# A change to a kernel

A Trainium2 kernel in raw Bass. Each change is traced through the code before it is run; then its result is given, and at the end why.

## The inputs

From the reference program:

~~~python
kernel_name = 'mk_hybrid_d1_jaxref_r8_6378d1'
~~~

The reference program's inputs, by name, type and shape:

~~~text
L0_attn_a_x: float32 [2, 1024, 512]
L0_attn_a_bv_q: float32 [4, 128]
L0_attn_a_bv_k: float32 [4, 128]
L0_attn_a_bv_v: float32 [4, 128]
L0_attn_b_Wqkv: float32 [512, 544]
L0_attn_b_Wo: float32 [512, 512]
L0_ffn_weight: float32 [512, 512]
L0_ffn_bias: float32 [512]
L0_ffn_gate_w: float32 [8, 512]
L0_ffn_in_channel_scale: float32 [8, 512]
L0_ffn_out_channel_scale: float32 [8, 512]
~~~

## The kernel

This version passes the check below. Parts that the changes do not touch are left out, as marked.

~~~python
from contextlib import ExitStack
import numpy as np
import concourse.bass as bass
import concourse.mybir as mybir
F32 = mybir.dt.float32
F32R = mybir.dt.float32r
BF16 = mybir.dt.bfloat16
ALU = mybir.AluOpType
ACT = mybir.ActivationFunctionType
AX = mybir.AxisListType
B, T, D = 2, 1024, 512
P = 128
NT = T // P
KT = D // P
CH = 512
NC = T // CH
TPC = CH // P
HA = 4
HB, DH = 32, 16
HP = P // 2
G = HB // 2
GQ = 4
QR = 32
E = 8
EPS = 1e-5
NEG = -1e30
R_SLOPE, R_OFF, R_MAX = 3 * DH, 3 * DH + 2, 3 * DH + 4
R_VALUE = R_SLOPE
NFIX = HP - R_SLOPE
NQS = 3
RS = 64
NPAIR = 3
NPB = 6
WORK = 2 * HA * T + 4 * TPC * CH + KT * CH
NKST = sum(2 * P * (a + 1) for a in range(NT // 2))
LEAD = 4
RATE_PERIOD = 4
MAX_RATE = 3
MOVE_BEHIND = 4
FIRST = 0
TAIL_AT = 52
KEYS_AT = 3
GROUP_ORDER = ("exp", "max", "pv", "exp", "max")
LAG = 2
def plan():
    units, events, count = [], [], {"act": 0, "dve": 0}
    def unit(who, kind, *args):
        count[who] += 1
        units.append(dict(kind=kind, args=args, who=who, order=count[who], k=len(units), slot=len(units) % NPAIR))
        events.append(("unit", units[-1]))
    def step(kind, *args):
        events.append((kind,) + args)
    def norm(b, l, c, stats=TPC):
        for t in range(TPC * (c + 1) - stats, TPC * (c + 1)):
            step("stats", b, l, t)
        step("norm", b, l, c)
    def turn(b, l, c):
        for t in range(TPC * c, TPC * (c + 1), 2):
            unit("act", "turn", b, l, t)
    def outs(b, f, *tiles):
        for t in tiles:
            unit("dve", "out", b, f, t)
            if f == 1 and t % 2 == 1:
                step("store", b, t - 1)
    def head(b):
        norm(b, 0, 0)
        turn(b, 0, 0)
        step("qT", b, 0)
    def sigs(b, m):
        for i in range(0, TPC * (m // HA + 1), 2):
            unit("act", "sig", b, m, i)
    def attn_a(b, first, last, *between):
        between = list(between)
        for m in range(first, last):
            c = m // HA
            for i in range(0, TPC * (c + 1), 2):
                unit("act", "sig", b, m, i)
                if between:
                    between.pop(0)()
            if m >= 1:
                step("weigh", b, m - 1)
    head(0)
    step("va", 0, 0)
    attn_a(0, 0, 1)
    norm(0, 0, 1)
    step("va", 0, 1)
    attn_a(0, 1, 2)
    unit("dve", "small", 0)
    step("channel_scales")
    step("sign")
    for b in range(B):
        if b == 0:
            attn_a(b, 2, 3)
            attn_a(b, 3, HA)
        else:
            step("weigh", b, 2)
            norm(b, 0, 1)
            step("va", b, 1)
        turn(b, 0, 1)
        step("qT", b, 1)
        if b == 0:
            unit("dve", "wT", 0, 0)
            unit("dve", "wT", 0, 1)
            step("halves")
        attn_a(b, HA, HA + 1)
        norm(b, 1, 0)
        attn_a(b, HA + 1, HA + 2)
        turn(b, 1, 0)
        unit("dve", "logits", b, 0, 0)
        attn_a(b, HA + 2, HA + 3, lambda: step("soft", b, 0, 0), lambda: unit("act", "rT", b, 0, 0),
               lambda: unit("dve", "ins", b, 0, 0, 0), lambda: unit("dve", "ins", b, 0, 0, 1))
        attn_a(b, HA + 3, NC * HA, *[lambda t=t: outs(b, 0, t) for t in range(TPC)])
        norm(b, 2, 0)
        step("weigh", b, NC * HA - 1)
        norm(b, 1, 1)
        turn(b, 2, 0)
        unit("dve", "q", b, 0, 0)
        turn(b, 1, 1)
        unit("dve", "logits", b, 0, 1)
        unit("dve", "q", b, 0, 1)
        step("soft", b, 0, 1)
        unit("act", "rT", b, 0, 1)
        unit("dve", "ins", b, 0, 1, 0)
        unit("dve", "ins", b, 0, 1, 1)
        unit("dve", "q", b, 0, 2)
        unit("dve", "q", b, 0, 3)
        step("stack", b, 0)
        step("stack", b, 1)
        outs(b, 0, *range(TPC, NT))
        norm(b, 2, 1)
        unit("act", "k", b, 0)
        unit("act", "v", b, 0)
        first, rest = softmax_events()
        def softmax(e):
            if e[0] == "unit":
                unit("act" if e[1] == "exp" else "dve", e[1], b, *e[2:])
                if e[1] == "mt" and e[2] == 1:
                    step("stack", b, 2)
                if e[1] == "mt" and e[2] == MOVE_BEHIND:
                    step("stack", b, 3)
            else:
                step(e[0], b, *e[1:])
        def some(n):
            for e in first[:n]:
                softmax(e)
            del first[:n]
        turn(b, 2, 1)
        for k in range(KT):
            unit("dve", "q", b, 1, k)
            some(FIRST)
        unit("act", "k", b, 1)
        some(FIRST)
        unit("act", "v", b, 1)
        some(len(first))
        tail = [lambda: norm(b, 3, 0), lambda: turn(b, 3, 0), lambda: unit("dve", "logits", b, 1, 0),
                lambda: step("soft", b, 1, 0), lambda: step("stats", b, 3, TPC),
                lambda: unit("act", "rT", b, 1, 0),
                lambda: unit("dve", "ins", b, 1, 0, 0), lambda: unit("dve", "ins", b, 1, 0, 1),
                lambda: outs(b, 1, 0), lambda: outs(b, 1, 1),
                lambda: step("stats", b, 3, TPC + 1), lambda: outs(b, 1, 2), lambda: outs(b, 1, 3)]
        if b + 1 < B:
            tail += [lambda: None, lambda: norm(b + 1, 0, 0), lambda: None,
                     lambda: turn(b + 1, 0, 0), lambda: step("qT", b + 1, 0)]
        group = 0
        for e in rest:
            softmax(e)
            if e[0] == "pv":
                group += 1
                if group > TAIL_AT and tail:
                    tail.pop(0)()
            if e == ("unit", "ot", NT - 1, 1) and b + 1 < B:
                assert not tail
                step("va", b + 1, 0)
                attn_a(b + 1, 0, 1)
        assert not tail
        norm(b, 3, 1, TPC - 2)
        if b + 1 < B:
            attn_a(b + 1, 1, 2)
        turn(b, 3, 1)
        unit("dve", "logits", b, 1, 1)
        step("soft", b, 1, 1)
        if b + 1 < B:
            sigs(b + 1, 2)
        unit("act", "rT", b, 1, 1)
        unit("dve", "ins", b, 1, 1, 0)
        unit("dve", "ins", b, 1, 1, 1)
        if b + 1 < B:
            step("weigh", b + 1, 1)
            sigs(b + 1, 3)
        outs(b, 1, *range(TPC, NT))
    return units, events
def softmax_events():
    groups = [(qt, half, kt) for qt in range(NT) for half in range(2) for kt in range(qt + 1)]
    extra = [[] for _ in groups]
    at, room_left = len(groups), 0
    first = []
    for qt in reversed(range(NT)):
        start = qt * (qt + 1) - LEAD
        if at > start:
            at, room_left = start, MAX_RATE
        us = [("mt", qt)] + [("max", qt, c, g) for c in reversed(range(qt // TPC + 1)) for g in reversed(range(G))]
        for u in us:
            if room_left == 0:
                at, room_left = at - 1, MAX_RATE - (at % RATE_PERIOD == 0)
            (extra[at] if at >= 0 else first).insert(0, ("unit",) + u)
            if u[0] == "max":
                room_left -= 1
    ev = []
    waiting = []
    for n, (qt, half, kt) in enumerate(groups):
        ahead = extra[n]
        waiting.append((qt, half, kt))
        exps = [("unit", "exp", qt, half, kt, gp) for gp in range(2)]
        for what in GROUP_ORDER:
            if what == "exp":
                ev.append(exps.pop(0))
            elif what == "max" and ahead:
                ev.append(ahead.pop(0))
            elif what == "pv" and len(waiting) > LAG:
                q2, h2, k2 = waiting.pop(0)
                ev.append(("pv", q2, h2, k2))
                ev += after(q2, h2, k2)
        ev += ahead
    for q2, h2, k2 in waiting:
        ev.append(("pv", q2, h2, k2))
        ev += after(q2, h2, k2)
    return first, put_off(ev)
def after(qt, half, kt):
    if kt < qt:
        return []
    return [("late", 1, ("unit", "ot", qt, half))] + ([("late", 2, ("unit", "tt", qt)), ("late", 3, ("unit", "wo", qt))] if half == 1 else [])
def put_off(ev):
    out, late = [], []
    for e in ev:
# ... lines 235 to 237 left out
        out.append(e)
        if e[0] == "pv":
            for x in late:
                x[0] -= 1
# ... lines 242 to 244 left out
def build(nc, x_in, bv_q, bv_k, bv_v, wqkv_in, wo_in, w_in, bias_in, gate_in, ics_in, ocs_in, cq_in, ramp_in, out):
    units, events = plan()
    with ExitStack() as ctx:
        def sb(name, shape, dt=F32):
            return ctx.enter_context(nc.sbuf_tensor(name, shape, dt))
        def psum(name, shape, dt=F32):
            return ctx.enter_context(nc.psum_tensor(name, shape, dt))
        def sem(name):
            return ctx.enter_context(nc.semaphore(name))
# ... lines 254 to 257 left out
        with nc.sbuf_tensor("xn", [P, NT, D], F32) as xn:
            pass
        qT_hi = sb("qT_hi", [P, NC, KT, CH], F32R)
        with nc.sbuf_tensor("work", [P, WORK], F32) as work:
            pass
        with nc.sbuf_tensor("before_early", [P, WORK - KT * CH], F32):
            with nc.sbuf_tensor("q_early", [P, KT, CH], F32R) as q_early:
# ... lines 265 to 268 left out
        with nc.sbuf_tensor("signs", [P, 2, KT, D], F32) as signs:
# ... lines 270 to 273 left out
        wk = sb("wk", [P, KT, 2, HP])
        wo = sb("wo", [P, KT, D])
        wT = sb("wT", [P, KT, D], F32R)
        narrow = sb("narrow", [P, T + 2 * D], F32R)
        rT = narrow[0:RS, 0:T]
        scales = narrow[0:RS, T:T + 2 * D].rearrange("r (a n) -> r a n", a=2)
        gateT = sb("gateT", [P, KT, E])
# ... lines 281 to 312 left out
        NQS_WORDS = G * 2 * P
        assert NQS_WORDS == HA * T == 2 * TPC * CH
        def area(at, *shape):
            n = int(np.prod(shape))
            names = "abcd"[:len(shape)]
            v = work[:, at:at + n]
            if len(shape) > 1:
                v = v.rearrange(f"p ({' '.join(names)}) -> p {' '.join(names)}", **dict(zip(names[1:], shape[1:])))
            return v
# ... lines 322 to 328 left out
        wraw, wsg = signs[:, 0, :, :], signs[:, 1, :, :]
        at = 2 * NQS_WORDS
        bv, hard, bsg, bdf, bnd = (area(at + 3 * P * i, 3, P)[0:HA] for i in range(5))
        at += 15 * P
        qks = area(at, P)[0:HA]
        sel = area(at + P, HA, P)[0:HA]
        at = 2 * NQS_WORDS + 2 * TPC * CH - 2 * D
        gate = area(at, D)[0:E]
        bias1 = area(at + D, D)[0:1]
        scale_raw = area(TPC * CH, 2, D)[0:RS]
        scale_lo = area(TPC * CH + 2 * D, 2, D)[0:RS]
# ... lines 340 to 343 left out
        otS = xnT[:, 0:2, CH:T]
        attT = xnT[:, 2, CH:T]
        att = xnT[:, 3, CH:T]
        pair = [psum(f"pair{i}", [P, 2, CH]) for i in range(NPAIR)]
        aux = [psum(f"aux{i}", [P, CH]) for i in range(2)]
# ... lines 349 to 365 left out
        filled = sem("filled")
        act_took = sem("act_took")
        dve_took = sem("dve_took")
# ... lines 369 to 396 left out
        pv_done = sem("pv_done")
        ot_ready = sem("ot_ready")
        rec_ready = sem("rec_ready")
        block = ctx.enter_context(nc.Block())
        def took_at(u):
            return took[u["who"]], u["order"]
        unit_of = {(u["kind"],) + u["args"]: u for u in units}
        def turned(b, l, t):
            return took_at(unit_of["turn", b, l, t - t % 2])
        def norm_T(l, c):
            return xnT_early if (l, c) == (1, 0) else xnT[:, :, c * CH:(c + 1) * CH]
        norm_order = {e[1:]: n for n, e in enumerate(e for e in events if e[0] == "norm")}
        stats_order = {e[1:]: n for n, e in enumerate(e for e in events if e[0] == "stats")}
        def normed(b, l, t):
            return norm_order[b, l, t // TPC] * TPC + t % TPC + 1
        def ffn_index(b, f, c):
            return (2 * b + f) * NC + c
        def tile_index(b, f, t):
            return (2 * b + f) * NT + t
        def last_max(b, qt):
            return unit_of["max", b, qt, qt // TPC, G - 1]
        def last_exp(b, qt):
            return unit_of["exp", b, qt, 1, qt, 1]
        exp_list = {b: [u for u in units if u["kind"] == "exp" and u["args"][0] == b] for b in range(B)}
        exp_index = {u["k"]: n for b in range(B) for n, u in enumerate(exp_list[b])}
        PV_PER = sum(2 * (q + 1) for q in range(NT))
        MASKS = TPC
        def pv_index(b, qt, half, kt):
            return b * PV_PER + qt * (qt + 1) + half * (qt + 1) + kt
        def diag_widths(c, i):
            return max(i * P - c * CH, 0)
        @block.sync
        def _(eng):
            xv = x_in.rearrange("b (t p) d -> b p t d", p=P)
            ov = out.rearrange("b (t p) d -> b p t d", p=P)
            def move_stack(b, a):
                if b == 0 and a == 0:
                    eng.wait_ge(cq_ready, 1)
                eng.wait_ge(*took_at(unit_of["q", b, a // 2, KT - 1]))
                if a >= NQS:
                    eng.wait_ge(filled, last_exp(b, 2 * (a - NQS) + 1)["k"] + 1)
                for j in range(2):
                    r = j * HP + R_SLOPE
                    for i in range(2):
                        at = (2 * i + j) * NFIX
                        eng.dma_start(qs_words[r:r + NFIX, a % NQS, :, i * P:(i + 1) * P],
                                      cq[at:at + NFIX, :, :].bitcast(F32)).then_inc(stack_moved[a], 16)
                lo = a % 2 * 2 * P
                for hh in range(8):
# ... lines 446 to 453 left out
            for e in events:
                if e[0] == "stack":
                    move_stack(*e[1:])
                elif e[0] == "store":
# ... lines 458 to 460 left out
                    if b + 1 < B:
                        eng.wait_ge(stored[t // 2], 16 * (b + 1))
                        eng.dma_start(x[:, t:t + 2, :], xv[b + 1, :, t:t + 2, :]).then_inc(x_loaded[t // 2], 16)
                elif e[0] == "unit" and e[1]["kind"] == "mt":
                    b, qt = e[1]["args"]
                    eng.wait_ge(*took_at(e[1]))
# ... lines 467 to 474 left out
        def _(eng):
# ... lines 476 to 498 left out
            def pad_weights():
                eng.wait_ge(big_loaded, 16 * 11)
                for j in range(2):
                    for part in range(3):
                        eng.tensor_copy(wk[:, :, j, part * DH:(part + 1) * DH], wqkv[:, :, HB * DH:HB * DH + DH]
                                        ).then_inc(pads_ready, 1)
                eng.tensor_copy(wk[:, :, 0, R_VALUE:HP], wqkv[:, :, HB * DH + DH:]).then_inc(pads_ready, 1)
            def after_norm(b, l, c):
                n = norm_order[b, l, c]
                mine = slice(TPC * c, TPC * (c + 1))
                eng.wait_ge(ln_var, n + 1)
                eng.tensor_tensor(rstd[:, mine], ve[:, mine], neghalf[:, mine], ALU.pow).then_inc(ln_rstd, 1)
                for t in range(TPC):
                    tile = TPC * c + t
                    if l in (1, 3):
                        eng.wait_ge(bias_copied, 1)
                        eng.wait_ge(xn_ready, normed(b, l, tile))
                        eng.tensor_tensor(x[:, tile, :], x[:, tile, :], bias_bc[:, :], ALU.add).then_inc(biased, 1)
            def stage_a_values(b, c):
                eng.wait_ge(setup_out, 2)
                if b > 0 and c == 0:
                    eng.wait_ge(pv_done, b * PV_PER)
                for t in range(TPC * c, TPC * (c + 1)):
                    eng.wait_ge(xn_ready, normed(b, 0, t))
                    eng.tensor_tensor(va[:, t, :], xn[:, t, :], vbc[:, :], ALU.mult).then_inc(va_ready, 1)
            def mask(u):
                b, m, i0 = u["args"]
                c = m // HA
                for i in (i0, i0 + 1):
                    if i >= TPC * c:
                        w = diag_widths(c, i)
                        blk = aw[m % 2][:, i, w:w + P]
                        eng.wait_ge(*took_at(u))
                        eng.affine_select(out=blk, in_=blk, compare_op=ALU.is_ge, fill=0.0, base=0,
                                          pattern=[[1, P]], channel_multiplier=-1).then_inc(aw_masked, 1)
            def stack_keys(b, c):
                eng.wait_ge(keys_step, 5 * (b * NC + c + 1))
                eng.wait_ge(biased, NT * (2 * b + 1))
                for a in (2 * c, 2 * c + 1):
                    n_k = 2 * P * (a + 1)
                    for j in range(2):
                        r = j * HP
                        eng.tensor_tensor(kst[a][r:r + HP, j, :], keys[r:r + HP, 0:n_k], ramp[r:r + HP, T - n_k:T],
                                          ALU.add).then_inc(kst_ready, 1)
                eng.wait_ge(kst_ready, b * NT + (c + 1) * NT // 2)
            for e in events:
# ... lines 545 to 550 left out
                elif e[0] == "halves":
                    eng.wait_ge(*took_at(unit_of["wT", 0, 1]))
                    eng.wait_ge(aw_masked, MASKS * HA)
                    eng.memset(kst_all[HP:P, 0, :].bitcast(F32), 0.0).then_inc(halves_zeroed, 1)
                    eng.wait_ge(halves_zeroed, 1)
                    eng.memset(kst_all[0:HP, 1, :].bitcast(F32), 0.0).then_inc(halves_zeroed, 1)
                    eng.wait_ge(halves_zeroed, 2)
                elif e[0] == "unit" and e[1]["kind"] == "sig":
                    mask(e[1])
                elif e[0] == "unit" and e[1]["kind"] == "k":
                    stack_keys(*e[1]["args"])
        @block.scalar
        def _(eng):
# ... lines 564 to 572 left out
            eng.dma_start(cq_raw, cq_in).then_inc(cq_loaded, 16)
            eng.dma_start(wraw, w_in.rearrange("(o p) h -> p o h", p=P)).then_inc(w_in_sem, 16)
            for kt in range(KT):
                for half in range(2):
                    w = wqkv[:, kt, 0:HB * DH].rearrange("p (m h n) -> p m h n", m=KT, h=2)
                    eng.dma_start(w[:, :, half, :],
                                  wqkv_in[kt * P:(kt + 1) * P, half * D // 2:(half + 1) * D // 2]
                                  .rearrange("p (m n) -> p m n", m=KT)).then_inc(big_loaded, 16)
            eng.dma_start(wqkv[:, :, HB * DH:], wqkv_in.rearrange("(k p) n -> p k n", p=P)[:, :, HB * DH:]
                          ).then_inc(big_loaded, 16)
            eng.dma_start(wo[:, :, :], wo_in.rearrange("(k p) n -> p k n", p=P)).then_inc(big_loaded, 16)
            eng.dma_start(ramp[:, :], ramp_in).then_inc(big_loaded, 16)
            for e in events:
                if e[0] == "sign":
                    eng.wait_ge(w_in_sem, 16)
                    eng.activation(wsg, wraw, ACT.Sign).then_inc(sign_ready, 1)
                if e[0] == "soft":
                    _, b, f, c = e
                    mine = slice(TPC * c, TPC * (c + 1))
                    eng.wait_ge(*took_at(unit_of["logits", b, f, c]))
                    eng.activation(lexp[:, mine, :], lsub[:, mine, :], ACT.Exp).then_inc(exp_ready, 1)
                if e[0] != "unit":
                    continue
                u = e[1]
                kind, args, bank = u["kind"], u["args"], pair[u["slot"]]
                if kind in ("turn", "sig", "rT", "out", "q", "k", "v", "exp"):
                    eng.wait_ge(filled, u["k"] + 1)
                if kind == "turn":
                    _, l, t = args
                    at = t % TPC * P
                    eng.activation(norm_T(l, t // TPC)[:, :, at:at + 2 * P], bank[:, :, :].rearrange("p a (b q) -> p (a b) q", b=2),
                                   ACT.Copy).then_inc(act_took, 1)
                elif kind == "sig":
                    b, m, i = args
                    c = m // HA
                    if m >= 2 and i == 0:
                        eng.wait_ge(av_done, b * HA * NC + m - 1)
                    if i + 1 < TPC * c:
                        eng.activation(aw[m % 2][:, i:i + 2, :], bank[:, :, :], ACT.Sigmoid).then_inc(act_took, 1)
                    else:
                        w0, w1 = diag_widths(c, i), diag_widths(c, i + 1)
                        eng.activation(aw[m % 2][:, i, w0:CH], bank[:, 0, w0:CH], ACT.Sigmoid)
                        eng.activation(aw[m % 2][:, i + 1, w1:CH], bank[:, 1, w1:CH], ACT.Sigmoid).then_inc(act_took, 1)
                elif kind == "rT":
                    c = args[2]
                    eng.activation(rT[:, c * CH:(c + 1) * CH], bank[0:RS, 0, :], ACT.Copy).then_inc(act_took, 1)
                elif kind == "ins":
                    b, f, c, kp = args
                    eng.wait_ge(*took_at(u))
                    if c >= 1 and kp == 0:
                        eng.wait_ge(filled, unit_of["out", b, f, TPC * c - 1]["k"] + 1)
                    eng.activation(h_hi[:, 2 * kp:2 * kp + 2, :], hf[c][:, kp, :, :], ACT.Copy).then_inc(hi_ready, 1)
                elif kind == "out":
                    b, f, t = args
                    if t % TPC >= 2:
                        eng.wait_ge(xf_added, tile_index(b, f, t - 2) + 1)
                    eng.activation(osb[f][t // TPC][:, t % 2, :], bank[:, 1, :], ACT.Copy).then_inc(os_ready, 1)
                elif kind == "q":
                    b, c, k = args
                    eng.activation(qT_hi[:, c, k, :], bank[:, 0, :], ACT.Copy).then_inc(qT_split, 1)
                elif kind == "k":
                    b, c = args
                    if c > 0:
                        eng.wait_ge(filled, unit_of["v", b, c - 1]["k"] + 1)
                        eng.wait_ge(keys_step, 5 * (b * NC + c - 1) + 1)
                    eng.activation(kv, bank[:, 0, :], ACT.Copy).then_inc(act_took, 1)
                elif kind == "v":
                    b, c = args
                    eng.activation(vb[:, TPC * c:TPC * (c + 1), 0:DH],
                                   bank[:, 0, :].rearrange("p (t d) -> p t d", d=P)[:, :, R_VALUE:R_VALUE + DH],
                                   ACT.Copy).then_inc(act_took, 1)
                elif kind == "exp":
                    b, n = args[0], exp_index[u["k"]]
                    if n == KEYS_AT:
                        eng.wait_ge(kst_ready, (b + 1) * NT)
                    if n in (NPB - 2, NPB - 1):
                        eng.wait_ge(stack_moved[0], 16 * 28 * (b + 1))
                        eng.wait_ge(stack_moved[1], 16 * 28 * (b + 1))
                    if n >= NPB:
                        _, qt, half, kt, _ = exp_list[b][n - NPB]["args"]
                        eng.wait_ge(pv_done, pv_index(b, qt, half, kt) + 1)
                    eng.activation(pb[:, n % NPB, :, :], bank[:, :, :], ACT.Exp).then_inc(act_took, 1)
        @block.tensor
        def _(eng):
            def room(u):
                if u["k"] >= NPAIR:
                    eng.wait_ge(*took_at(units[u["k"] - NPAIR]))
            eng.wait_ge(const_ready, 11)
            eng.wait_ge(bind_step, 7)
            eng.transpose(aux[0][:, 0:HA], qks[:, :], ident[0:HA, 0:HA]).then_inc(setup_pe, 1)
            for h in range(HA):
                mm = eng.matmul(aux[1][:, h * P:(h + 1) * P], sel[:, h, :], bnd[:, 2, :], start=True, stop=True)
            mm.then_inc(setup_pe, 1)
            def weigh(b, m):
                c, h = divmod(m, HA)
                n = b * HA * NC + m
                eng.wait_ge(*took_at(unit_of["sig", b, m, TPC * (c + 1) - 2]))
                eng.wait_ge(aw_masked, MASKS * (n + 1))
                eng.wait_ge(va_ready, NT * b + TPC * (c + 1))
                if m >= 2:
                    eng.wait_ge(xa_added, n - 1)
                elif b > 0:
                    eng.wait_ge(ot_ready, 2 * NT * b)
                for t in range(TPC * c, TPC * c + TPC):
                    lo = (t - TPC * c) * P
                    for i in range(t + 1):
                        mm = eng.matmul(aux[n % 2][:, lo:lo + P], aw[m % 2][:, i, lo:lo + P],
                                        va[:, i, h * P:(h + 1) * P], start=(i == 0), stop=(i == t))
                mm.then_inc(av_done, 1)
            def pv(b, qt, half, kt):
                if kt == 0 and qt * 2 + half >= 2:
                    eng.wait_ge(ot_ready, (b * NT + qt) * 2 + half - 1)
                for gp in range(2):
                    u = unit_of["exp", b, qt, half, kt, gp]
                    eng.wait_ge(*took_at(u))
                    for i in range(2):
                        j = 2 * gp + i
                        mm = eng.matmul(aux[half][j * QR:(j + 1) * QR, :], vb[:, kt, :],
                                        pb[:, exp_index[u["k"]] % NPB, i, :], start=(kt == 0), stop=(kt == qt),
                                        tile_position=(0, j * QR))
                mm.then_inc(pv_done, 1)
            for e in events:
                if e[0] == "weigh":
                    weigh(*e[1:])
                if e[0] == "pv":
                    pv(*e[1:])
                if e[0] != "unit":
                    continue
# ... lines 701 to 703 left out
                room(u)
                if kind == "small":
                    eng.wait_ge(small_loaded, 32)
                    eng.matmul(bank[:, 0, :], ones1[:, :], bias1[:, :], start=True, stop=True)
                    for kt in range(KT):
                        mm = eng.transpose(bank[:, 1, kt * E:(kt + 1) * E], gate[:, kt * P:(kt + 1) * P],
                                           ident[0:E, 0:E])
                elif kind == "wT":
                    _, kp = args
                    eng.wait_ge(sign_ready, 1)
                    for kt in (2 * kp, 2 * kp + 1):
                        for o in range(KT):
                            mm = eng.transpose(bank[:, kt % 2, o * P:(o + 1) * P], wsg[:, o, kt * P:(kt + 1) * P],
                                               ident[:, :])
                elif kind == "turn":
                    _, l, t0 = args
                    for t in (t0, t0 + 1):
                        eng.wait_ge(xn_ready, normed(b, l, t))
                        for kt in range(KT):
                            at = (kt % 2 * 2 + t - t0) * P
                            mm = eng.transpose(bank[:, kt // 2, at:at + P], xn[:, t, kt * P:(kt + 1) * P], ident[:, :])
                elif kind == "sig":
                    _, m, i0 = args
                    c, h = divmod(m, HA)
                    eng.wait_ge(qT_ready, (b * NC + c) * HA + h + 1)
                    for i in (i0, i0 + 1):
                        w = diag_widths(c, i)
                        mm = eng.matmul(bank[:, i - i0, w:CH], xnT[:, h, i * P:(i + 1) * P],
                                        qT[:, h, c * CH + w:(c + 1) * CH], start=True, stop=True)
                elif kind == "logits":
                    _, f, c = args
                    for t in range(TPC):
                        tile = TPC * c + t
                        eng.wait_ge(*turned(b, 2 * f + 1, tile))
                        for kt in range(KT):
                            mm = eng.matmul(bank[:, 0, t * E:(t + 1) * E], norm_T(2 * f + 1, c)[:, kt, t * P:(t + 1) * P],
                                            gateT[:, kt, :], start=(kt == 0), stop=(kt == KT - 1))
                elif kind == "rT":
                    _, f, c = args
                    eng.wait_ge(soft_step, 6 * ffn_index(b, f, c) + 6)
                    for t in range(TPC):
                        mm = eng.transpose(bank[0:RS, 0, t * P:(t + 1) * P], rstk[:, TPC * c + t, :], ident[:, :])
                elif kind == "ins":
                    _, f, c, kp = args
                    eng.wait_ge(*took_at(unit_of["rT", b, f, c]))
                    for i in range(2):
                        k = 2 * kp + i
                        mm = eng.matmul(bank[:, i, :], scales[:, 0, k * P:(k + 1) * P], rT[:, c * CH:(c + 1) * CH],
                                        start=True, stop=True)
                elif kind == "out":
                    _, f, t = args
                    eng.wait_ge(lo_ready, 2 * ffn_index(b, f, t // TPC) + 2)
                    eng.matmul(bank[:, 1, :], rT[:, t * P:(t + 1) * P], scales[:, 1, :], start=True, stop=True)
                    parts = [(h, kt) for h in (h_hi, h_lo) for kt in range(KT)]
                    for m, (h, kt) in enumerate(parts):
                        mm = eng.matmul(bank[:, 0, :], h[:, kt, t % TPC * P:(t % TPC + 1) * P], wT[:, kt, :],
                                        start=(m == 0), stop=(m == len(parts) - 1))
                elif kind == "q":
# ... lines 762 to 772 left out
                elif kind == "v":
                    _, c = args
                    eng.wait_ge(*took_at(unit_of["k", b, c]))
                    for t in range(TPC):
                        mm = eng.transpose(bank[:, 0, t * P:(t + 1) * P], kv[:, t * P:(t + 1) * P], ident[:, :])
                elif kind == "max":
                    _, qt, c, g = args
                    w = min(CH, (qt + 1) * P - c * CH)
# ... lines 781 to 790 left out
                elif kind == "mt":
# ... lines 792 to 796 left out
                    mm = eng.transpose(bank[0:HB, 0, 0:P], nmx[:, qt % 2, :], ident[:, :])
                elif kind == "exp":
                    _, qt, half, kt, gp = args
                    g = (2 * half + gp) * GQ
                    eng.wait_ge(max_moved[qt % 2], 16 * 4 * ((b * NT + qt) // 2 + 1))
                    eng.wait_ge(*took_at(unit_of["v", b, NC - 1]))
                    for i in range(2):
                        mm = eng.matmul(bank[:, i, :], kst[qt // 2][:, i, kt * P:(kt + 1) * P],
                                        qs[:, qt // 2 % NQS, g:g + GQ, qt % 2 * P:(qt % 2 + 1) * P],
                                        start=True, stop=kt < qt)
                    if kt == qt:
                        for i in range(2):
                            mm = eng.matmul(bank[:, i, :], identb[:, :],
                                            negtriT[:, :].unsqueeze(1).to_broadcast([P, GQ, P]),
                                            start=False, stop=True)
                elif kind == "ot":
                    _, qt, half = args
                    eng.wait_ge(ot_ready, (b * NT + qt) * 2 + half + 1)
                    for g in range(GQ):
                        mm = eng.transpose(bank[:, 0, g * P:(g + 1) * P], otS[:, half, g * P:(g + 1) * P], ident[:, :])
                elif kind == "tt":
                    _, qt = args
                    eng.wait_ge(*took_at(unit_of["ot", b, qt, 1]))
                    for kt in range(KT):
                        mm = eng.transpose(bank[:, 0, kt * P:(kt + 1) * P], att[:, kt * P:(kt + 1) * P], ident[:, :])
                elif kind == "wo":
                    _, qt = args
                    eng.wait_ge(*took_at(unit_of["tt", b, qt]))
                    for kt in range(KT):
                        mm = eng.matmul(bank[:, 0, :], attT[:, kt * P:(kt + 1) * P], wo[:, kt, :],
                                        start=(kt == 0), stop=(kt == KT - 1))
                mm.then_inc(filled, 1)
        @block.vector
        def _(eng):
# ... lines 831 to 846 left out
            eng.wait_ge(setup_pe, 1)
            eng.tensor_copy(wqk[:, :], aux[0][:, 0:HA]).then_inc(setup_out, 1)
            eng.wait_ge(setup_pe, 2)
            eng.tensor_copy(vbc[:, :], aux[1][:, :]).then_inc(setup_out, 1)
            eng.wait_ge(const_ready, 11)
            eng.tensor_reduce(key_scale[:, 1:2], ident[:, R_VALUE:HP], AX.X, ALU.add).then_inc(key_scale_step, 1)
# ... lines 853 to 855 left out
            def channel_scales():
                eng.wait_ge(scales_loaded, 128)
                eng.tensor_copy(scales[:, :, :], scale_raw).then_inc(scales_step, 1)
                eng.wait_ge(cq_loaded, 16)
                eng.tensor_copy(cq[:, :, :], cq_raw).then_inc(cq_ready, 1)
                eng.wait_ge(scales_step, 1)
                eng.tensor_tensor(scale_lo[QR:RS], scale_raw[QR:RS], scales[QR:RS, :, :].bitcast(F32), ALU.subtract
                                  ).then_inc(scales_step, 1)
                eng.wait_ge(scales_step, 2)
                eng.tensor_copy(scales[QR:RS, :, :], scale_lo[QR:RS]).then_inc(scales_step, 1)
            def tile_ready(b, l, t):
                if l == 0:
                    eng.wait_ge(x_loaded[t // 2], 16 * (b + 1))
                elif l == 1:
                    eng.wait_ge(xa_added, b * HA * NC + HA * (t // TPC + 1))
                elif l == 2:
                    eng.wait_ge(xf_added, tile_index(b, 0, t) + 1)
                else:
                    eng.wait_ge(*took_at(unit_of["wo", b, t]))
            def norm(b, l, c):
                n = norm_order[b, l, c]
                tiles = range(TPC * c, TPC * (c + 1))
                mine = slice(TPC * c, TPC * (c + 1))
                for t in tiles:
                    eng.wait_ge(ln_stats, stats_order[b, l, t] + 1)
                    eng.bn_aggr(mv[:, t, :], st[:, t, :]).then_inc(ln_aggr, 1)
                eng.wait_ge(ln_aggr, (n + 1) * TPC)
                eng.tensor_scalar(ve[:, mine], mv[:, mine, 1], EPS, None, ALU.add).then_inc(ln_var, 1)
                if l == 3:
                    for a in (2 * c, 2 * c + 1):
                        eng.wait_ge(stack_moved[a], 16 * 28 * (b + 1))
                eng.wait_ge(ln_rstd, n + 1)
                for t in tiles:
                    eng.tensor_scalar(xn[:, t, :], x[:, t, :], mv[:, t, 0:1], rstd[:, t:t + 1],
                                      ALU.subtract, ALU.mult).then_inc(xn_ready, 1)
            def route(b, f, c):
                n = ffn_index(b, f, c)
                mine = slice(TPC * c, TPC * (c + 1))
                eng.wait_ge(exp_ready, n + 1)
                eng.tensor_reduce(lsum[:, mine], lexp[:, mine, :], AX.X, ALU.add).then_inc(soft_step, 1)
                eng.wait_ge(soft_step, 6 * n + 2)
                eng.reciprocal(lrec[:, mine], lsum[:, mine]).then_inc(soft_step, 1)
                eng.wait_ge(soft_step, 6 * n + 3)
                eng.tensor_tensor(rt[:, mine, :], lexp[:, mine, :],
                                  lrec[:, mine].unsqueeze(2).to_broadcast([P, TPC, E]), ALU.mult).then_inc(soft_step, 1)
                eng.wait_ge(soft_step, 6 * n + 4)
                eng.tensor_copy(rt_hi[:, mine, :], rt[:, mine, :]).then_inc(rt_split, 1)
                eng.wait_ge(rt_split, n + 1)
                places = rstk[:, mine, :].rearrange("p t (a e) -> p t a e", a=2)
                both = [P, TPC, 2, E]
                hi = rt_hi[:, mine, :].bitcast(F32).unsqueeze(2).to_broadcast(both)
                eng.tensor_copy(places[:, :, :, 0:E], hi).then_inc(soft_step, 1)
                eng.tensor_tensor(places[:, :, :, E:2 * E], rt[:, mine, :].unsqueeze(2).to_broadcast(both), hi,
                                  ALU.subtract).then_inc(soft_step, 1)
            for e in events:
# ... lines 911 to 913 left out
                    _, b, l, t = e
                    tile_ready(b, l, t)
                    eng.bn_stats(st[:, t, :], x[:, t, :]).then_inc(ln_stats, 1)
                elif e[0] == "norm":
                    norm(*e[1:])
                elif e[0] == "qT":
                    _, b, c = e
                    eng.wait_ge(*turned(b, 0, TPC * c + TPC - 1))
                    for h in range(HA):
                        eng.tensor_scalar(qT[:, h, c * CH:(c + 1) * CH], xnT[:, h, c * CH:(c + 1) * CH],
                                          wqk[:, h:h + 1], None, ALU.mult).then_inc(qT_ready, 1)
                elif e[0] == "weigh":
                    _, b, m = e
                    c, h = divmod(m, HA)
                    n = b * HA * NC + m
                    xs = x[:, TPC * c:TPC * c + TPC, h * P:(h + 1) * P]
                    eng.wait_ge(av_done, n + 1)
                    eng.tensor_tensor(xs, aux[n % 2][:, :].rearrange("p (t q) -> p t q", q=P), xs, ALU.add
                                      ).then_inc(xa_added, 1)
                elif e[0] == "soft":
                    route(*e[1:])
                elif e[0] == "pv":
                    _, b, qt, half, kt = e
                    if kt == qt:
                        eng.wait_ge(pv_done, pv_index(b, qt, half, kt) + 1)
                        if qt > 0:
                            eng.wait_ge(filled, unit_of["ot", b, qt - 1, half]["k"] + 1)
                        eng.tensor_copy(otS[:, half, :], aux[half][:, :]).then_inc(ot_ready, 1)
                if e[0] != "unit":
                    continue
                u = e[1]
                kind, args, bank = u["kind"], u["args"], pair[u["slot"]]
                b = args[0]
                if kind in ("small", "wT", "logits", "ins", "max", "mt", "ot", "tt", "wo"):
                    eng.wait_ge(filled, u["k"] + 1)
                if kind == "small":
                    eng.tensor_copy(bias_bc[:, :], bank[:, 0, :]).then_inc(bias_copied, 1)
                    eng.tensor_copy(gateT[:, :, :], bank[:, 1, 0:KT * E].rearrange("p (k e) -> p k e", e=E)
                                    ).then_inc(dve_took, 1)
                elif kind == "wT":
                    _, kp = args
                    eng.tensor_copy(wT[:, 2 * kp:2 * kp + 2, :], bank[:, :, :]).then_inc(dve_took, 1)
                elif kind == "logits":
                    _, f, c = args
                    mine = slice(TPC * c, TPC * (c + 1))
                    lg = bank[:, 0, 0:TPC * E].rearrange("p (t e) -> p t e", e=E)
                    eng.tensor_reduce(lmax[:, mine], lg, AX.X, ALU.max).then_inc(soft_step, 1)
                    eng.wait_ge(soft_step, 6 * ffn_index(b, f, c) + 1)
                    eng.tensor_tensor(lsub[:, mine, :], lg, lmax[:, mine].unsqueeze(2).to_broadcast([P, TPC, E]),
                                      ALU.subtract).then_inc(dve_took, 1)
                elif kind == "ins":
                    _, f, c, kp = args
                    if f == 1 and c == 0 and kp == 0:
                        for a in range(NT // 2):
                            eng.wait_ge(stack_moved[a], 16 * 28 * (b + 1))
                    eng.tensor_tensor(hf[c][:, kp, :, :], bank[:, :, :],
                                      norm_T(2 * f + 1, c)[:, 2 * kp:2 * kp + 2, :], ALU.mult).then_inc(dve_took, 1)
                    eng.wait_ge(hi_ready, 2 * ffn_index(b, f, c) + kp + 1)
                    eng.tensor_tensor(h_lo[:, 2 * kp:2 * kp + 2, :], hf[c][:, kp, :, :],
                                      h_hi[:, 2 * kp:2 * kp + 2, :].bitcast(F32), ALU.subtract).then_inc(lo_ready, 1)
                elif kind == "out":
# ... lines 975 to 977 left out
                    eng.wait_ge(os_ready, n + 1)
                    eng.tensor_tensor(o, bank[:, 0, :], o, ALU.mult).then_inc(dve_took, 1)
                    eng.wait_ge(*took_at(u))
                    eng.wait_ge(biased, n + 1)
                    eng.tensor_tensor(x[:, t, :], o, x[:, t, :], ALU.add).then_inc(xf_added, 1)
                elif kind == "q":
                    _, c, k = args
                    eng.wait_ge(qT_split, (b * NC + c) * KT + k + 1)
                    eng.tensor_tensor(qT_lo[c][:, k, :], bank[:, 0, :], qT_hi[:, c, k, :].bitcast(F32), ALU.subtract
                                      ).then_inc(dve_took, 1)
                elif kind == "k":
                    _, c = args
# ... lines 990 to 994 left out
                    for n, r in enumerate((QR, HP + QR)):
                        eng.tensor_copy(kst[-1][r:r + DH, n, cols], keys[r:r + DH, cols]).then_inc(keys_step, 1)
                        eng.wait_ge(keys_step, 5 * (b * NC + c) + 2 * n + 2)
                        eng.tensor_tensor(keys[r:r + DH, cols], keys[r:r + DH, cols],
                                          kst[-1][r:r + DH, n, cols].bitcast(F32), ALU.subtract).then_inc(keys_step, 1)
                elif kind == "max":
                    _, qt, c, g = args
                    w = min(CH, (qt + 1) * P - c * CH)
                    o = mx[:, qt % 2, c, :] if qt >= TPC else nmx[:, qt % 2, :]
                    if 2 <= qt < TPC and g == 0:
                        eng.wait_ge(filled, unit_of["mt", b, qt - 2]["k"] + 1)
                    o = o.rearrange("p (j g) -> p j g", j=2)[:, :, g]
                    eng.tensor_reduce(o, bank[:, :, 0:w], AX.X, ALU.max, negate=True).then_inc(dve_took, 1)
                    if c == qt // TPC and g == G - 1 and qt >= TPC:
                        eng.wait_ge(*took_at(u))
                        eng.wait_ge(filled, unit_of["mt", b, qt - 2]["k"] + 1)
                        eng.tensor_tensor(nmx[:, qt % 2, :], mx[:, qt % 2, 0, :], mx[:, qt % 2, 1, :], ALU.min
                                          ).then_inc(max_ready, 1)
                elif kind == "mt":
                    _, qt = args
                    if qt >= 2 or b > 0:
                        eng.wait_ge(max_moved[qt % 2], 16 * 4 * ((b * NT + qt) // 2))
                    eng.tensor_copy(mT_hi[:, qt % 2, :], bank[0:HB, 0, 0:P]).then_inc(max_split, 1)
                    eng.wait_ge(max_split, b * NT + qt + 1)
                    eng.tensor_tensor(mT_lo[:, qt % 2, :], bank[0:HB, 0, 0:P], mT_hi[:, qt % 2, :].bitcast(F32),
                                      ALU.subtract).then_inc(dve_took, 1)
                elif kind == "ot":
                    _, qt, half = args
                    o = bank[:, 0, :].rearrange("p (h d) -> p h d", d=QR)
                    eng.reciprocal(rec[:, half, :].unsqueeze(2), o[:, :, DH:DH + 1]).then_inc(rec_ready, 1)
                    eng.wait_ge(rec_ready, (b * NT + qt) * 2 + half + 1)
                    if qt > 0 and half == 0:
                        eng.wait_ge(filled, unit_of["tt", b, qt - 1]["k"] + 1)
                    eng.tensor_tensor(att[:, half * D // 2:(half + 1) * D // 2].rearrange("p (h d) -> p h d", d=DH),
                                      o[:, :, 0:DH], rec[:, half, :].unsqueeze(2).to_broadcast([P, HB // 2, DH]),
                                      ALU.mult).then_inc(dve_took, 1)
                elif kind == "tt":
                    _, qt = args
                    if qt > 0:
                        eng.wait_ge(filled, unit_of["wo", b, qt - 1]["k"] + 1)
                    eng.tensor_copy(attT[:, :], bank[:, 0, :]).then_inc(dve_took, 1)
                elif kind == "wo":
                    _, qt = args
                    eng.tensor_tensor(x[:, qt, :], bank[:, 0, :], x[:, qt, :], ALU.add).then_inc(dve_took, 1)
def split12(v):
    hi = (((v.view(np.uint32) + np.uint32(0x800)) >> np.uint32(12)) << np.uint32(12)).view(np.float32)
    return hi, v - hi
def constants():
    base = 2.0 ** (-2.0 ** (-(np.log2(HB) - 3)))
    slope = (base ** np.arange(1, HB + 1, dtype=np.float64)).astype(np.float32)
    cq = np.zeros((2, 2, NFIX, G, P), np.float32)
    ramp = np.zeros((P, T), np.float32)
    for j in range(2):
        for g in range(G):
            half, gp, g4 = g // 8, g // 4 % 2, g % 4
            s = slope[16 * half + 4 * g4 + 2 * gp + j]
            for a in range(2):
                cq[a, j, 0, g, :], cq[a, j, 1, g, :] = split12(np.full(P, s, np.float32))
                off = (-s.astype(np.float64) * (a * P + np.arange(P))).astype(np.float32)
                cq[a, j, 2, g, :], cq[a, j, 3, g, :] = split12(off)
        ramp[j * HP + R_SLOPE:j * HP + R_OFF, :] = np.arange(T) - (T - 2 * P)
        ramp[j * HP + R_OFF:j * HP + R_MAX + 2, :] = 1.0
    cq = cq.reshape(4 * NFIX, G, P)
    return cq, ramp
_INS = ["L0_attn_a_x", "L0_attn_a_bv_q", "L0_attn_a_bv_k", "L0_attn_a_bv_v", "L0_attn_b_Wqkv", "L0_attn_b_Wo",
        "L0_ffn_weight", "L0_ffn_bias", "L0_ffn_gate_w", "L0_ffn_in_channel_scale", "L0_ffn_out_channel_scale"]
def kernel(**inputs):
    import concourse.bacc as _bacc
    from concourse.bass_utils import run_bass_kernel_spmd as _run
    nc = _bacc.Bacc("TRN2", target_bir_lowering=False, num_devices=1)
    arrays = {f"in_{n}_dram": np.ascontiguousarray(inputs[n]) for n in _INS}
    cq, ramp = constants()
    arrays["slope_rows_dram"], arrays["position_rows_dram"] = cq, ramp
    args = [nc.dram_tensor(n, a.shape, mybir.dt.from_np(a.dtype), kind="ExternalInput").ap() for n, a in arrays.items()]
    out = nc.dram_tensor("out_0_dram", (B, T, D), F32, kind="ExternalOutput").ap()
    build(nc, *args, out)
    r = _run(nc, [arrays], core_ids=[0])
    return r.results[0]["out_0_dram"]
~~~

## The check

Each version is built for the chip and then run in the instruction-level simulator with its race detector on. The run must end, and the outputs must be finite and agree with the reference within bounds. A version can fail by a data race, a semaphore race, a deadlock, NaN or inf, wrong values, a read of memory that it has not written, or a refusal by the build. The simulator fills memory that was never written with NaN and refuses most reads of bytes that still belong to an earlier tile.

## Change 1, to the kernel above

~~~diff
--- before.py
+++ after.py
@@ -34,10 +34,10 @@
 WORK = 2 * HA * T + 4 * TPC * CH + KT * CH
 NKST = sum(2 * P * (a + 1) for a in range(NT // 2))
 LEAD = 4
-RATE_PERIOD = 4
 MAX_RATE = 3
+THIRD_BEHIND = 1
 MOVE_BEHIND = 4
-FIRST = 0
+FIRST = 1
 TAIL_AT = 52
 KEYS_AT = 3
 GROUP_ORDER = ("exp", "max", "pv", "exp", "max")
@@ -133,8 +133,8 @@
         first, rest = softmax_events()
         def softmax(e):
             if e[0] == "unit":
-                unit("act" if e[1] == "exp" else "dve", e[1], b, *e[2:])
-                if e[1] == "mt" and e[2] == 1:
+                unit("act" if e[1] in ("exp", "tt") else "dve", e[1], b, *e[2:])
+                if e[1] == "mt" and e[2] == THIRD_BEHIND:
                     step("stack", b, 2)
                 if e[1] == "mt" and e[2] == MOVE_BEHIND:
                     step("stack", b, 3)
@@ -151,6 +151,8 @@
         unit("act", "k", b, 1)
         some(FIRST)
         unit("act", "v", b, 1)
+        if THIRD_BEHIND < 0:
+            step("stack", b, 2)
         some(len(first))
         tail = [lambda: norm(b, 3, 0), lambda: turn(b, 3, 0), lambda: unit("dve", "logits", b, 1, 0),
                 lambda: step("soft", b, 1, 0), lambda: step("stats", b, 3, TPC),
@@ -201,7 +203,7 @@
         us = [("mt", qt)] + [("max", qt, c, g) for c in reversed(range(qt // TPC + 1)) for g in reversed(range(G))]
         for u in us:
             if room_left == 0:
-                at, room_left = at - 1, MAX_RATE - (at % RATE_PERIOD == 0)
+                at, room_left = at - 1, MAX_RATE
             (extra[at] if at >= 0 else first).insert(0, ("unit",) + u)
             if u[0] == "max":
                 room_left -= 1
@@ -591,11 +593,18 @@
                     mine = slice(TPC * c, TPC * (c + 1))
                     eng.wait_ge(*took_at(unit_of["logits", b, f, c]))
                     eng.activation(lexp[:, mine, :], lsub[:, mine, :], ACT.Exp).then_inc(exp_ready, 1)
+                if e[0] == "pv":
+                    _, b, qt, half, kt = e
+                    if kt == qt:
+                        eng.wait_ge(pv_done, pv_index(b, qt, half, kt) + 1)
+                        if qt > 0:
+                            eng.wait_ge(filled, unit_of["ot", b, qt - 1, half]["k"] + 1)
+                        eng.activation(otS[:, half, :], aux[half][:, :], ACT.Copy).then_inc(ot_ready, 1)
                 if e[0] != "unit":
                     continue
                 u = e[1]
                 kind, args, bank = u["kind"], u["args"], pair[u["slot"]]
-                if kind in ("turn", "sig", "rT", "out", "q", "k", "v", "exp"):
+                if kind in ("turn", "sig", "rT", "out", "q", "k", "v", "exp", "tt"):
                     eng.wait_ge(filled, u["k"] + 1)
                 if kind == "turn":
                     _, l, t = args
@@ -641,6 +650,11 @@
                     eng.activation(vb[:, TPC * c:TPC * (c + 1), 0:DH],
                                    bank[:, 0, :].rearrange("p (t d) -> p t d", d=P)[:, :, R_VALUE:R_VALUE + DH],
                                    ACT.Copy).then_inc(act_took, 1)
+                elif kind == "tt":
+                    b, qt = args
+                    if qt > 0:
+                        eng.wait_ge(filled, unit_of["wo", b, qt - 1]["k"] + 1)
+                    eng.activation(attT, bank[:, 0, :], ACT.Copy).then_inc(act_took, 1)
                 elif kind == "exp":
                     b, n = args[0], exp_index[u["k"]]
                     if n == KEYS_AT:
@@ -932,19 +946,12 @@
                                       ).then_inc(xa_added, 1)
                 elif e[0] == "soft":
                     route(*e[1:])
-                elif e[0] == "pv":
-                    _, b, qt, half, kt = e
-                    if kt == qt:
-                        eng.wait_ge(pv_done, pv_index(b, qt, half, kt) + 1)
-                        if qt > 0:
-                            eng.wait_ge(filled, unit_of["ot", b, qt - 1, half]["k"] + 1)
-                        eng.tensor_copy(otS[:, half, :], aux[half][:, :]).then_inc(ot_ready, 1)
                 if e[0] != "unit":
                     continue
                 u = e[1]
                 kind, args, bank = u["kind"], u["args"], pair[u["slot"]]
                 b = args[0]
-                if kind in ("small", "wT", "logits", "ins", "max", "mt", "ot", "tt", "wo"):
+                if kind in ("small", "wT", "logits", "ins", "max", "mt", "ot", "wo"):
                     eng.wait_ge(filled, u["k"] + 1)
                 if kind == "small":
                     eng.tensor_copy(bias_bc[:, :], bank[:, 0, :]).then_inc(bias_copied, 1)
@@ -1028,11 +1035,6 @@
                     eng.tensor_tensor(att[:, half * D // 2:(half + 1) * D // 2].rearrange("p (h d) -> p h d", d=DH),
                                       o[:, :, 0:DH], rec[:, half, :].unsqueeze(2).to_broadcast([P, HB // 2, DH]),
                                       ALU.mult).then_inc(dve_took, 1)
-                elif kind == "tt":
-                    _, qt = args
-                    if qt > 0:
-                        eng.wait_ge(filled, unit_of["wo", b, qt - 1]["k"] + 1)
-                    eng.tensor_copy(attT[:, :], bank[:, 0, :]).then_inc(dve_took, 1)
                 elif kind == "wo":
                     _, qt = args
                     eng.tensor_tensor(x[:, qt, :], bank[:, 0, :], x[:, qt, :], ALU.add).then_inc(dve_took, 1)
~~~

### Trace

1. The diff in order.
- Constants: `RATE_PERIOD` goes, `THIRD_BEHIND = 1` comes, `FIRST` goes from 0 to 1.
- `softmax`: "tt" units become "act"; stack 2 is keyed on `THIRD_BEHIND`.
- After `v`: a conditional stack 2 step.
- `softmax_events`: always 3 maxes a group.
- ScalarE: a "pv" branch copies `aux[half]` to `otS` and increments `ot_ready`; "tt" joins the `filled` list; a "tt" branch copies a pair bank to `attT` and increments `act_took`.
- VectorE: the same two branches and the list entry go.

2. Constants. `THIRD_BEHIND` is 1, so `e[2] == THIRD_BEHIND` equals the old test and `if THIRD_BEHIND < 0` never runs: stack 2 is stepped once, behind `mt` 1. The only use of `RATE_PERIOD` in the printed lines was the one replaced.

3. Does the new rate place a max before its stack can arrive? Starts are qt(qt+1)-4: 52, 38, 26, 16, 8, 2, -2, -4 for qt 7 down to 0. qt 7: `mt` in group 52, 32 maxes in 52 down to 42. qt 6: reset to 38, maxes 38 to 28. qt 5: 26 to 16, one place left. qt 4: `mt` in 16, maxes 16 to 5. qt 3: `mt` in 5, maxes 5 to 0. qt 2: `mt` and one max in 0, 15 maxes into `first`. qt 1 and 0: 17 each into `first`, giving 49 entries. Every `mt` stands about four groups or more ahead of its first exp (qt 4 at group 20, qt 7 at 56).

4. Stack 3 reuses slot 0 and waits `filled, last_exp(b, 1)["k"] + 1`. That exp lies in group 5. The first max of qt 6 lies in group 28 and `mt` 4, behind which the step stands, in group 16. On sync the order is `mt` 4's move, then stack 3, then `mt` 5, so VectorE's `mt` 6 wait on `max_moved[0]` does not depend on stack 3. No cycle here.

5. `FIRST = 1`: `some(1)` runs after q(b,1,0) to q(b,1,3) and after k(b,1), so max(0,0,g) for g = 0 to 4 now precedes v(b,1). Are their operands ready? They use query stack 0, stepped earlier and waiting on `unit_of["q", b, 0, KT - 1]`, and `kst[0]`, written by `stack_keys(b, 0)` after k(b,0). That call waits `keys_step` 5*(2b+1) and `biased` 8*(2b+1); norms (1,0) and (1,1) of this batch precede it. It adds 4 to `kst_ready`. So the data can arrive without k(b,1). The waits on TensorE for a max are lines 781 to 790, left out: a wait there for all keys, `(b + 1) * NT`, would hang, but nothing printed shows one. The printed full-key wait sits on ScalarE at exp `n == KEYS_AT`, later.

6. The five maxes write `nmx[:, 0, 0..]` on VectorE after their `filled`. For b = 1 the last reader of `nmx[:, 0, :]` was TensorE's transpose for `mt` 6 of batch 0, long before that `filled` value. Pair slots simply shift: `slot=len(units) % NPAIR` and `room(u)` both follow the list, so each bank still waits on its previous taker.

7. The "tt" move and its counts. `unit("act" ...)` raises the act count once per tt; ScalarE's branch gives one `act_took`, and VectorE's `dve_took` for tt is gone together with its count. `wo` on TensorE waits `took_at(unit_of["tt", b, qt])`, now `act_took`. The "pv" copy gives only `ot_ready`, so it does not disturb `act_took`. Each of the two semaphores keeps one incrementing engine.

8. Could ScalarE stall on something later in its own queue? At the pv event with kt == qt, it waits `pv_index + 1`. TensorE's pv needs the exps of that group, emitted at least two groups before (`LAG = 2`), hence earlier on ScalarE. First trip: pv(0,0,0) is index 0, wait 1. Middle: pv(3,1,3) is 12+4+3 = 19, wait 20. Last of batch 0: 56+8+7 = 71, wait 72. The second wait, ot(qt-1, half), is a late-1 unit; pv(qt, half, qt) comes several pv events later. For tt(qt), wo(qt-1) is late 3 of the previous tile, also earlier. `put_off` is partly unseen, but its countdown is per pv. All new waits point backward in one event list.

9. `otS` bytes, `xnT[:, 0:2, CH:T]`, had another writer before. The first write in a batch follows turn(b,2,1) on ScalarE; readers of that turn are the q and k matmuls of chunk 1, which precede pv on TensorE. The Trainium skill, in its TensorE page, says matmuls complete in program order, so `pv_done` covers them. VectorE's earlier reads in `ins` of layer 1 precede turn(b,2,1) through norm (2,1): VectorE's `xn_ready` follows them, though a same-engine order alone is not completion; h_lo from `ins` feeds `lo_ready`, on which `out` waits, and `xf_added` from those outs feeds stats (2,·). That closes it.

10. Rewriting `otS[:, half]` waits for ot(qt-1, half) filled, its transpose reader. `attT` rewriting waits wo(qt-1) filled, its matmul reader. At the end turn(b,3,1) overwrites `otS`, `att` and `attT` only after norm (3,1), whose stats wait `took` of each wo.

11. PSUM. pv into `aux[half]` for tile qt waits `ot_ready` (b*NT+qt)*2+half-1: for qt 1 half 0, value 1, the copy of (0,0). Batch 1's weigh 0 waits 16, all copies of batch 0. So ScalarE's reads never meet TensorE in a bank; aux 0 and aux 1 are separate tensors of 2 KiB each. The PSUM page of the Trainium skill requires ordering by bank, and it holds. For tt, `room` protects the pair bank.

12. Waits removed from VectorE: `pv_done` and ot filled. Does a later VectorE write lean on them? `ot`, `wo`, `ins` and `logits` still wait `filled` of their own unit, and TensorE's in-order completion puts every earlier pv behind it. `att` is written after ot's `filled`, which follows `ot_ready`.

13. Operands: `ACT.Copy` from fp32 PSUM [P, 512] to SBUF [P, 512]; ScalarE may read PSUM, and turn already writes `xnT` this way. `attT` is a sliced view, passed like `kv`.

14. Weighing: no fault in printed lines. The riskiest access is ScalarE's read of `aux[half]` into `otS`, closed by `pv_done` before and `ot_ready` after. The residual doubt is the hidden max waits under `FIRST = 1`. Forecast: it passes.

Verdict before the run: it passes the check (chance of passing: 84 in 100).

### Result

The version passed the check.

## Why change 1 passed

A near version failed with a semaphore race:

~~~text
SemaphoreRace: Activation (I-991) increments semaphore 125:dve_took from 93 to 94 and is not ordered after PE (I-3503)'s wait for it >= 93, which can be met by DVE (I-10093) (incremented it to 93) and also by this update: on hardware the wait may pass after either.
~~~

From that version to this one:

~~~diff
--- before.py
+++ after.py
@@ -655,5 +655,5 @@
                     if qt > 0:
                         eng.wait_ge(filled, unit_of["wo", b, qt - 1]["k"] + 1)
-                    eng.activation(attT, bank[:, 0, :], ACT.Copy).then_inc(dve_took, 1)
+                    eng.activation(attT, bank[:, 0, :], ACT.Copy).then_inc(act_took, 1)
                 elif kind == "exp":
                     b, n = args[0], exp_index[u["k"]]
~~~

Moving "tt" to ScalarE could break most easily in its unit bookkeeping. The diff changes two things together. `unit("act" if e[1] in ("exp", "tt") else "dve", ...)` makes `took_at` give `act_took` with an act order number. The ScalarE branch ends `.then_inc(act_took, 1)`. So every `act_took` increment comes from ScalarE and every `dve_took` increment from VectorE, each one per unit in event order. A value reached on either semaphore therefore names exactly one unit.

The near version differs only in `.then_inc(dve_took, 1)` on that activation. There the message has Activation (I-991) raise `dve_took` from 93 to 94 without being ordered after PE (I-3503)'s wait for 93, which DVE (I-10093) could also meet. The deciding rule is this: where each increment adds 1, as here, an increment that a `>=` wait does not count must be ordered after that wait or after the increments that the wait counts.

The moved "pv" copy increments only `ot_ready`, and ScalarE is now that semaphore's sole incrementer. The data is guarded too. `eng.wait_ge(pv_done, pv_index(b, qt, half, kt) + 1)` precedes the read of `aux[half]`. The `filled` waits on ot and wo of the previous tile precede rewriting `otS` and `attT`. TensorE reuses `aux` only after `ot_ready`. None of these waits points to a later event in the shared list.

On a chip. No chip run of this version is shown, and a pass in the simulator leaves that open.

The trace in hindsight. The forecast was right. Step 7 decided it: one incrementing engine per took semaphore, with the owner and the increment moved together.

Step 3, "Every `mt` stands about four groups or more ahead of its first exp", is false: `mt` 0 and `mt` 1 lie in `first`, before group 0, and their first exps are in groups 0 and 2.

Step 8, "emitted at least two groups before", is false for the last two: the pv of groups 70 and 71 are flushed after the loop, one and zero groups after their exps, though still behind them.

Step 12, "Waits removed from VectorE: `pv_done` and ot filled", is incomplete: the tt unit's own `filled` wait and the wait for wo(qt-1) `filled` left VectorE too. VectorE's `wo` still waits for its own `filled`, and both waits now stand on ScalarE before it writes `attT`.

Step 5 left the max waits open, and step 9's q and k readers rest partly on left-out lines. The pass settles that no hidden max wait hangs under `FIRST = 1`.

To carry over. When a unit moves to another engine and completion is counted per engine, check that its owner label, its increment and its removed old increment all move together, so that each counting semaphore keeps one incrementing engine.
